# Reordered start-up of the attention phase (two-group layer norm, one PSUM bank per transposed row block), transposed-context split moved to the vector engine, and one loop driver with peeled iterations

A Trainium2 kernel in raw Bass, reviewed for correctness before it was run.

## The reference

~~~python
import numpy as np
import jax
import jax.numpy as jnp
def _softmax(x, axis=-1):
    return jax.nn.softmax(x, axis=axis)
def _gelu(x):
    return jax.nn.gelu(x, approximate=True)
def _silu(x):
    return jax.nn.silu(x)
def _sigmoid(x):
    return jax.nn.sigmoid(x)
def _layernorm(x, axis=-1, eps=1e-05):
    m = jnp.mean(x, axis=axis, keepdims=True)
    v = jnp.var(x, axis=axis, keepdims=True)
    return (x - m) / jnp.sqrt(v + eps)
def _scatter_add(tgt, idx, src, axis=0):
    return tgt.at[idx].add(src)
def _segment_sum(src, seg, n):
    return jax.ops.segment_sum(src, seg, n)
kernel_name = 'mk_xattn_ffn_d1_seqx_r4_c0eb26'
def setup_inputs(seed: int=0):
    np.random.seed(seed)
    _w = jnp.asarray
    def _rec_inputs():
        import jax
        import jax.numpy as jnp
        _rk = jax.random.key(seed)
        x = -0.0003929 + 0.9999 * jax.random.normal(jax.random.fold_in(_rk, 1), (8, 112, 512), jnp.float32)
        _lenS = 112 - jax.random.randint(jax.random.fold_in(_rk, 7), (8,), 0, max(1, 112 // 4) + 1, jnp.int32)
        _lenS2 = 375 - jax.random.randint(jax.random.fold_in(_rk, 8), (8,), 0, max(1, 375 // 4) + 1, jnp.int32)
        _ctx_1024P = jax.random.normal(jax.random.fold_in(_rk, 11), (8, 16, 256), jnp.float32)
        _ctx_1024c = jax.random.dirichlet(jax.random.fold_in(_rk, 511), 0.3 * jnp.ones((16,), jnp.float32), (8, 375))
        _ctx_1024t = jnp.einsum('bsk,bkd->bsd', _ctx_1024c, _ctx_1024P)
        _ctx_1024t = _ctx_1024t * jax.lax.rsqrt(jnp.mean(jnp.square(_ctx_1024t)) + 1e-12) * 0.953939
        ctx_1024 = 0.000227908 + 0.99994 * (_ctx_1024t + 0.3 * jax.random.normal(jax.random.fold_in(_rk, 611), (8, 375, 256), jnp.float32))
        return (x, ctx_1024)
    x, ctx_1024 = _rec_inputs()
    def _L0_xattn_setup():
        import jax, jax.numpy as jnp
        import numpy as np
        EPS = 1e-05
        def rmsnorm(x, g, eps=EPS):
            var = jnp.mean(jnp.square(x), axis=-1, keepdims=True)
            return x * jax.lax.rsqrt(var + eps) * g
        key = jax.random.key(seed)
        ks = jax.random.split(key, 8)
        B, Sq, Skv = (2, 1024, 128)
        dim, cdim, H, D = (512, 256, 16, 128)
        inner = H * D
        s = lambda f: 1.0 / np.sqrt(f)
        return {'hidden_states': jax.random.normal(ks[0], (B, Sq, dim), jnp.float32), 'encoder_hidden_states': jax.random.normal(ks[1], (B, Skv, cdim), jnp.float32), 'Wq': jax.random.normal(ks[2], (dim, inner), jnp.float32) * s(dim), 'Wk': jax.random.normal(ks[3], (cdim, inner), jnp.float32) * s(cdim), 'Wv': jax.random.normal(ks[4], (cdim, inner), jnp.float32) * s(cdim), 'Wo': jax.random.normal(ks[5], (inner, dim), jnp.float32) * s(inner), 'gq': jnp.ones((D,), jnp.float32), 'gk': jnp.ones((D,), jnp.float32)}
    _L0_xattn_all = _L0_xattn_setup()
    _L0_xattn_in = {k: v for k, v in _L0_xattn_all.items() if k in ('Wq', 'Wk', 'Wv', 'Wo', 'gq', 'gk')}
    del _L0_xattn_all
    def _L0_ffn_setup():
        import jax, jax.numpy as jnp
        import numpy as np
        Q = 127.0
        def _round_ste(v):
            return v + jax.lax.stop_gradient(jnp.round(v) - v)
        def quantize_rowwise(x):
            absmax = jnp.max(jnp.abs(x), axis=1, keepdims=True)
            q = jnp.clip(_round_ste(x * (Q / absmax)), -Q, Q)
            return (q, absmax)
        def quantize_global(w):
            absmax = jnp.max(jnp.abs(w))
            q = jnp.clip(_round_ste(w * (Q / absmax)), -Q, Q)
            return (q, absmax)
        def int8_matmul_dequant_bias(a_q, b_q_t, state_a, state_b, bias):
            acc = jnp.matmul(a_q, b_q_t)
            return acc * (state_a * state_b / (Q * Q)) + bias
        key = jax.random.key(seed)
        k1, k2, k3, k4, k5 = jax.random.split(key, 5)
        B, S, D, H = (4, 512, 512, 2048)
        x = jax.random.normal(k1, (B, S, D), dtype=jnp.float32)
        W1 = jax.random.normal(k2, (H, D), dtype=jnp.float32) * (1.0 / np.sqrt(D))
        B1 = jax.random.normal(k3, (H,), dtype=jnp.float32) * 0.02
        W2 = jax.random.normal(k4, (D, H), dtype=jnp.float32) * (1.0 / np.sqrt(H))
        B2 = jax.random.normal(k5, (D,), dtype=jnp.float32) * 0.02
        return {'x': x, 'W1': W1, 'B1': B1, 'W2': W2, 'B2': B2}
    _L0_ffn_all = _L0_ffn_setup()
    _L0_ffn_in = {k: v for k, v in _L0_ffn_all.items() if k in ('W1', 'B1', 'W2', 'B2')}
    del _L0_ffn_all
    return {'x': x, 'ctx_1024': ctx_1024, 'L0_xattn_Wq': _L0_xattn_in['Wq'], 'L0_xattn_Wk': _L0_xattn_in['Wk'], 'L0_xattn_Wv': _L0_xattn_in['Wv'], 'L0_xattn_Wo': _L0_xattn_in['Wo'], 'L0_xattn_gq': _L0_xattn_in['gq'], 'L0_xattn_gk': _L0_xattn_in['gk'], 'L0_ffn_W1': _L0_ffn_in['W1'], 'L0_ffn_B1': _L0_ffn_in['B1'], 'L0_ffn_W2': _L0_ffn_in['W2'], 'L0_ffn_B2': _L0_ffn_in['B2']}
def reference(x, ctx_1024, L0_xattn_Wq, L0_xattn_Wk, L0_xattn_Wv, L0_xattn_Wo, L0_xattn_gq, L0_xattn_gk, L0_ffn_W1, L0_ffn_B1, L0_ffn_W2, L0_ffn_B2):
    import jax
    import jax.numpy as jnp
    def _L0_xattn_ref(hidden_states, encoder_hidden_states, Wq, Wk, Wv, Wo, gq, gk):
        import jax, jax.numpy as jnp
        import numpy as np
        EPS = 1e-05
        def rmsnorm(x, g, eps=EPS):
            var = jnp.mean(jnp.square(x), axis=-1, keepdims=True)
            return x * jax.lax.rsqrt(var + eps) * g
        B, Sq, _ = hidden_states.shape
        Skv = encoder_hidden_states.shape[1]
        D = gq.shape[0]
        H = Wq.shape[1] // D
        scale = 1.0 / np.sqrt(D)
        q = (hidden_states @ Wq).reshape(B, Sq, H, D)
        k = (encoder_hidden_states @ Wk).reshape(B, Skv, H, D)
        v = (encoder_hidden_states @ Wv).reshape(B, Skv, H, D)
        q = rmsnorm(q, gq)
        k = rmsnorm(k, gk)
        scores = jnp.einsum('bqhd,bkhd->bhqk', q, k) * scale
        attn = jax.nn.softmax(scores, axis=-1)
        out = jnp.einsum('bhqk,bkhd->bqhd', attn, v)
        out = out.reshape(B, Sq, H * D)
        return out @ Wo
    def _L0_ffn_ref(x, W1, B1, W2, B2):
        import jax, jax.numpy as jnp
        import numpy as np
        Q = 127.0
        def _round_ste(v):
            return v + jax.lax.stop_gradient(jnp.round(v) - v)
        def quantize_rowwise(x):
            absmax = jnp.max(jnp.abs(x), axis=1, keepdims=True)
            q = jnp.clip(_round_ste(x * (Q / absmax)), -Q, Q)
            return (q, absmax)
        def quantize_global(w):
            absmax = jnp.max(jnp.abs(w))
            q = jnp.clip(_round_ste(w * (Q / absmax)), -Q, Q)
            return (q, absmax)
        def int8_matmul_dequant_bias(a_q, b_q_t, state_a, state_b, bias):
            acc = jnp.matmul(a_q, b_q_t)
            return acc * (state_a * state_b / (Q * Q)) + bias
        X1 = x.reshape(-1, x.shape[-1])
        X1_q, sX1 = quantize_rowwise(X1)
        W1_q, sW1 = quantize_global(W1)
        X2_pre = int8_matmul_dequant_bias(X1_q, W1_q.T, sX1, sW1, B1)
        X2 = jax.nn.gelu(X2_pre, approximate=True)
        X2_q, sX2 = quantize_rowwise(X2)
        W2_q, sW2 = quantize_global(W2)
        out = int8_matmul_dequant_bias(X2_q, W2_q.T, sX2, sW2, B2)
        return out.reshape(*x.shape[:-1], -1)
    x = x + _L0_xattn_ref(_layernorm(x, axis=-1), ctx_1024, L0_xattn_Wq, L0_xattn_Wk, L0_xattn_Wv, L0_xattn_Wo, L0_xattn_gq, L0_xattn_gk)
    x = x + _L0_ffn_ref(_layernorm(x, axis=-1), L0_ffn_W1, L0_ffn_B1, L0_ffn_W2, L0_ffn_B2)
    return x
_drawn_inputs = setup_inputs
def setup_inputs(seed=0):
    import zlib
    import numpy as np
    out = dict(_drawn_inputs(seed))
    spreads = {'L0_xattn_gq': (1.0, 0.2), 'L0_xattn_gk': (1.0, 0.2)}
    factors = {'L0_ffn_B2': 3.974}
    for name, (base, spread) in spreads.items():
        noise = np.random.default_rng([zlib.crc32(name.encode()), seed]).standard_normal(out[name].shape)
        drawn = base * np.exp(spread * noise) if base else spread * noise
        out[name] = jnp.asarray(drawn.astype(out[name].dtype))
    for name, factor in factors.items():
        out[name] = (out[name] * factor).astype(out[name].dtype)
    return out
~~~

## The kernel before

This version passed the check below.

Parts that the change does not touch are left out, as marked.

~~~python
from contextlib import ExitStack
import concourse.bass as bass
from concourse import mybir
from concourse.alu_op_type import AluOpType as ALU
ACT = mybir.ActivationFunctionType
AX = mybir.AxisListType
F32 = mybir.dt.float32
F32R = mybir.dt.float32r
BF16 = mybir.dt.bfloat16
P = 128
B, SQ, SKV = 8, 112, 375
D, CD, H, DH, F = 512, 256, 16, 128, 2048
TOK = B * SQ
NT = TOK // P
G = 2
NG = H // G
NB = 4
NI = NG * B // NB
HT = NB * SQ
KT, CT = D // P, CD // P
KC = 3
KP = SKV // KC
WCH = 2 * D * F // (P * 1024)
SK = SKV + 1
GROUPS = (range(0, 4), range(4, NT))
EPS = 1e-5
QMAX = 127.0
MAGIC = 1.5 * 2.0 ** 23
LN_EXP_TABLES = 6
PRODUCTS = ((0, 0), (0, 1), (1, 0))
def wait(eng, sem, value):
    if isinstance(value, int) and value <= 0:
        return
    eng.wait_ge(sem, value)
def settle(eng, sem):
    eng.sem_inc(sem, 1)
def steps(it):
    return [(it, b) for b in range(1, NB)] + [(it + 1, 0)]
def run(eng, step):
    step(0, 0)
    for it, b in steps(0):
        step(it, b)
    with eng.Fori(1, NI - 1) as i:
        for it, b in steps(i):
            step(it, b)
    for it, b in steps(NI - 1) + [(NI, 1), (NI, 2)]:
        step(it, b)
def by_halves(eng, step):
    step(0, 0, 0)
    for half in range(2):
        first = half * NG
        for it, b in steps(first):
            step(it, b, half if it == first else None)
        with eng.Fori(first + 1, first + NG - 1) as i:
            for it, b in steps(i):
                step(it, b, None)
        for it, b in steps(first + NG - 1):
            step(it, b, 1 if (it, b) == (NG, 0) else None)
    step(NI, 1, None)
def lives(it, b, lag):
    return not isinstance(it, int) or 0 <= it * NB + b - lag < NI * NB
def first_of(it, value):
    return isinstance(it, int) and it == value
class Chain:
    def __init__(self, eng, sem):
        self.eng, self.sem, self.n = eng, sem, 0
    def __call__(self, ins):
        self.n += 1
        ins.then_inc(self.sem, 1)
        self.eng.wait_ge(self.sem, self.n)
def attention(nc, ctx, x, ctx_t, ctx_r, wq, wk, wv, wo, gq, gk, w12, shared):
    Y = shared.Y
    def sb(name, shape, dt=F32):
        return ctx.enter_context(nc.sbuf_tensor(name, shape, dt))
    def halves(name, shape):
        return [sb(name + part, shape, F32R) for part in ("_hi", "_lo")]
    def sem(name):
        return ctx.enter_context(nc.semaphore(name))
# ... lines 79 to 87 left out
    CTX = halves("CTX", [P, NB, KC, CD])
    WQ = halves("WQ", [P, KT, G * DH])
    WK = halves("WK", [P, CT, G * DH])
    WV = halves("WV", [P, CT, G * DH])
    WO = halves("WO", [P, G, D])
# ... lines 93 to 96 left out
    Q = halves("Q", [P, G, HT])
    qf = sb("qf", [P, G, HT])
    qr = sb("qr", [P, G, HT])
    O = halves("O", [P, G, HT])
    K = [halves(f"K{s}", [P, G, SK]) for s in range(2)]
    ksq = sb("ksq", [P, G, SK])
    KSQ = halves("KSQ", [P, G, SK])
    kr = sb("kr", [P, G, SK])
    prob = [sb(f"prob{s}", [P, G, SK]) for s in range(2)]
    small = [sb(f"small{s}", [P, 4, G]) for s in range(2)]
    PT = [halves(f"PT{s}", [P, KC, G * SQ]) for s in range(2)]
    PC = halves("PC", [P, CT, G, HT])
    kps = [ctx.enter_context(nc.psum_tensor(f"kps{h}", [P, 512], F32)) for h in range(G)]
    sps = [ctx.enter_context(nc.psum_tensor(f"sps{h}", [P, 512], F32)) for h in range(G)]
    xps = [ctx.enter_context(nc.psum_tensor(f"xps{h}", [P, 512], F32)) for h in range(2)]
    tps = ctx.enter_context(nc.psum_tensor("tps", [P, 512], F32))
    cps = ctx.enter_context(nc.psum_tensor("cps", [P, 512], F32))
    d_x = [sem(f"d_x{j}") for j in range(NT)]
    d_g, d_a, d_b, d_ct, d_c = (sem(n) for n in ("d_g", "d_a", "d_b", "d_ct", "d_c"))
    s_const, s_eps, s_dve, s_act = sem("s_const"), sem("s_eps"), sem("s_dve"), sem("s_act")
    s_xn, s_xt, s_xh, s_xl = sem("s_xn"), sem("s_xt"), sem("s_xh"), sem("s_xl")
    s_mv, s_rt, s_g = sem("s_mv"), sem("s_rt"), sem("s_g")
    s_wa, s_wb, s_ct, s_c = sem("s_wa"), sem("s_wb"), sem("s_ct"), sem("s_c")
    p_q, p_k, p_n, p_s, p_t, p_c, p_qn, p_o, p_y = (
        sem(n) for n in ("p_q", "p_k", "p_n", "p_s", "p_t", "p_c", "p_qn", "p_o", "p_y"))
    a_qf, a_lnq, a_rq, a_qhi, a_sq, a_khi, a_ln, a_rk, a_exp, a_pthi, a_pchi, a_ohi = (
        sem(n) for n in ("a_qf", "a_lnq", "a_rq", "a_qhi", "a_sq", "a_khi", "a_ln", "a_rk", "a_exp", "a_pthi",
                         "a_pchi", "a_ohi"))
    v_qn, v_qlo, v_klo, v_max, v_nb, v_rs, v_pn, v_ptlo, v_pclo, v_olo, v_y = (
        sem(n) for n in ("v_qn", "v_qlo", "v_klo", "v_max", "v_nb", "v_rs", "v_pn", "v_ptlo", "v_pclo", "v_olo", "v_y"))
    n_pool, n_dve = sem("n_pool"), sem("n_dve")
    g_qs, g_ks = sem("g_qs"), sem("g_ks")
    d_wm, v_wm, v_wred = sem("d_wm"), sem("v_wm"), sem("v_wred")
    x_rows = x.rearrange("(j p) d -> p j d", p=P)
    wq_v = wq.rearrange("(k p) (g n) -> p k g n", p=P, n=G * DH)
    wk_v = wk.rearrange("(k p) (g n) -> p k g n", p=P, n=G * DH)
    wv_v = wv.rearrange("(k p) (g n) -> p k g n", p=P, n=G * DH)
    wo_v = wo.rearrange("(g h p) n -> p g h n", p=P, h=G)
    ctx_t_v = ctx_t.rearrange("b (k p) s -> b p k s", p=P)
    ctx_r_v = ctx_r.rearrange("b (c p) d -> b p c d", p=KP)
    block = ctx.enter_context(nc.Block())
    @block.sync
    def _(sp):
        for j in range(NT):
            sp.dma_start(Y[:, j * D:(j + 1) * D], x_rows[:, j, :]).then_inc(d_x[j], 16)
        sp.dma_start(g[:, 0:1], gq.rearrange("(p a) -> p a", a=1)).then_inc(d_g, 16)
        sp.dma_start(g[:, 1:2], gk.rearrange("(p a) -> p a", a=1)).then_inc(d_g, 16)
        a4 = raw_a[:, :].rearrange("p (k n) -> p k n", k=KT)
        a2 = raw_a[:, :].rearrange("p (h n) -> p h n", h=G)
        b2 = raw_b[:, :].rearrange("p (k n) -> p k n", k=CT)
        sp.dma_start(b2, wk_v[:, :, 0, :]).then_inc(d_b, 16)
        sp.dma_start(a4, wq_v[:, :, 0, :]).then_inc(d_a, 16)
        def context(n):
            wait(sp, s_ct, 2 * n)
            sp.dma_start(raw_ct[:, :, :], ctx_t_v[n]).then_inc(d_ct, 16)
            wait(sp, s_c, 2 * n)
            sp.dma_start(raw_c[0:KP, :, :], ctx_r_v[n]).then_inc(d_c, 16)
        def weights(it, b):
            before, after = (it + (NG - 1)) % NG, (it + 1) % NG
            if b == 0:
                wait(sp, s_wb, 4 * it)
                sp.dma_start(b2, wv_v[:, :, before, :]).then_inc(d_b, 16)
            if b == 1:
                wait(sp, s_wa, 4 * it)
                sp.dma_start(a2, wo_v[:, before, :, :]).then_inc(d_a, 16)
            if b == 2:
                wait(sp, s_wa, 4 * it + 2)
                sp.dma_start(a4, wq_v[:, :, after, :]).then_inc(d_a, 16)
                wait(sp, v_wm, it + 1)
                if first_of(it, NI - 1):
                    wait(sp, p_q, G * NI)
                    for c in range(WCH // 2):
                        sp.dma_start(shared.W1[:, c * 1024:(c + 1) * 1024], w12[c]).then_inc(shared.d_w1, 16)
                else:
                    sp.dma_start(wst[:, :], w12[it + 1]).then_inc(d_wm, 16)
            if b == 3:
                wait(sp, s_wb, 4 * it + 2)
                sp.dma_start(b2, wk_v[:, :, after, :]).then_inc(d_b, 16)
                if first_of(it, NI - 1):
                    wait(sp, p_k, G * NB * NI)
                    sp.dma_start(shared.X[:, :, :], x_rows).then_inc(shared.d_x, 16)
        def step(it, b, half):
            if half is not None:
                context(half * NB + b)
            if first_of(it, 0) and b == 1:
                sp.dma_start(wst[:, :], w12[0]).then_inc(d_wm, 16)
            if first_of(it, 0) and b < 2 or first_of(it, NI) and b > 1:
                return
            weights(it, b)
        by_halves(sp, step)
    @block.gpsimd
    def _(pool):
        pool.memset(eps[:, :], EPS).then_inc(s_eps, 1)
        pool.memset(ident[:, :], 0.0).then_inc(s_const, 1)
        pool.memset(ones[:, :].bitcast(F32), 1.0).then_inc(s_const, 1)
        pool.wait_ge(s_const, 1)
        pool.affine_select(out=ident[:, :], in_=ident[:, :], compare_op=ALU.not_equal, fill=1.0, base=0,
                           pattern=[[-1, P]], channel_multiplier=1).then_inc(s_const, 1)
        def split(raw, hi, lo, sem_, done):
            settle(pool, n_pool)
            pool.tensor_scalar(hi, raw, 1.0, 0.0, ALU.mult, ALU.add).then_inc(sem_, 1)
            wait(pool, sem_, done + 1)
            pool.tensor_tensor(lo, raw, hi.bitcast(F32), ALU.subtract).then_inc(sem_, 1)
        def flat(t):
            return t[:, :, :].rearrange("p a b -> p (a b)")
        def split_ctx_t(half, b):
            n = half * NB + b
            wait(pool, d_ct, 16 * (n + 1))
            if half:
                wait(pool, p_k, G * (NB * (NG - 1) + b + 1))
            split(flat(raw_ct), CTXT[0][:, b].rearrange("p a b -> p (a b)"),
                  CTXT[1][:, b].rearrange("p a b -> p (a b)"), s_ct, 2 * n)
        def split_ctx(half, b):
            n = half * NB + b
            wait(pool, d_c, 16 * (n + 1))
            if half:
                wait(pool, p_c, NB * (NG - 1) + b + 1)
            split(raw_c[0:KP].rearrange("p a b -> p (a b)"), CTX[0][0:KP, b].rearrange("p a b -> p (a b)"),
                  CTX[1][0:KP, b].rearrange("p a b -> p (a b)"), s_c, 2 * n)
        def q_squares(it):
            for h in range(G):
                wait(pool, a_qf, G * it + h + 1)
                split(qr[:, h, :], Q[0][:, h, :], Q[1][:, h, :], g_qs, 4 * it + 2 * h)
        def k_squares(it, b):
            t = it * NB + b
            for h in range(G):
                wait(pool, a_sq, G * t + h + 1)
                wait(pool, p_n, G * t + (h + 1 - G))
                split(ksq[:, h, :], KSQ[0][:, h, :], KSQ[1][:, h, :], g_ks, 4 * t + 2 * h)
        def split_wv(it):
            wait(pool, d_b, 16 * (2 * it + 1))
            split(raw_b[:, :], flat(WV[0]), flat(WV[1]), s_wb, 4 * it)
        def split_wo(it):
            wait(pool, d_a, 16 * (2 * it + 1))
            split(raw_a[:, :], flat(WO[0]), flat(WO[1]), s_wa, 4 * it)
        def split_wq(it):
            wait(pool, d_a, 16 * (2 * it + 2))
            split(raw_a[:, :], flat(WQ[0]), flat(WQ[1]), s_wa, 4 * it + 2)
        def split_wk(it):
            wait(pool, d_b, 16 * (2 * it + 2))
            wait(pool, p_k, G * NB * it + G * NB)
            split(raw_b[:, :], flat(WK[0]), flat(WK[1]), s_wb, 4 * it + 2)
        def step(it, b, half=None):
            if lives(it, b, 0):
                if half is not None and (half, b) != (0, 0):
                    split_ctx_t(half, b)
                if b == 0:
                    q_squares(it)
                k_squares(it, b)
                if half is not None:
                    split_ctx(half, b)
            if b == 0 and not first_of(it, 0):
                if first_of(it, NI):
                    wait(pool, p_o, G * (NI - 1))
                split_wv(it)
            if b == 1 and not first_of(it, 0):
                if first_of(it, NI):
                    wait(pool, p_y, 4 * (NI - 1))
                split_wo(it)
            if b == 2 and lives(it, b, 0):
                split_wq(it)
            if b == 3:
                split_wk(it)
                if first_of(it, NI - 1):
                    for n in range(2):
                        pool.wait_ge(v_wred, n + 1)
                        pool.partition_all_reduce(shared.wall[:, n:n + 1], wred[:, n:n + 1], P,
                                                  bass.bass_isa.ReduceOp.max).then_inc(shared.s_wall, 1)
        pool.wait_ge(d_b, 16)
        split(raw_b[:, :], flat(WK[0]), flat(WK[1]), s_wb, 0)
        split_ctx_t(0, 0)
        pool.wait_ge(d_a, 16)
        split(raw_a[:, :], flat(WQ[0]), flat(WQ[1]), s_wa, 0)
        by_halves(pool, step)
    @block.tensor
    def _(pe):
        def transposes_of_x():
            pe.wait_ge(s_const, 3)
            for j in range(NT):
                pe.wait_ge(s_xn, j + 1)
                wait(pe, s_xl, j - 1)
                for k in range(KT):
                    ins = pe.transpose(xps[j % 2][:, k * P:(k + 1) * P],
                                       Y[:, j * D + k * P:j * D + (k + 1) * P], ident[:, :])
                ins.then_inc(s_xt, 1)
        def q_projection(it):
            if first_of(it, 0):
                pe.wait_ge(s_xl, NT)
                pe.wait_ge(s_wa, 2)
            else:
                pe.wait_ge(s_wa, 4 * it)
                pe.wait_ge(a_lnq, G * it)
                wait(pe, v_olo, G * (it - 1))
            col = (it // NG) * HT
            for h in range(G):
                n = 0
                for k in range(KT):
                    for st, mo in PRODUCTS:
                        ins = pe.matmul(xps[h][:, 0:HT], WQ[st][:, k, h * DH:(h + 1) * DH],
                                        XT[mo][:, k, bass.ds(col, HT)], start=(n == 0), stop=(n == 3 * KT - 1))
                        n += 1
                ins.then_inc(p_q, 1)
        def k_projection(it, b):
            t = it * NB + b
            if b == 0:
                pe.wait_ge(s_wb, 2 if isinstance(it, int) and it == 0 else 4 * it)
            pe.wait_ge(s_ct, 2 * NB * (it // NG) + 2 * b + 2)
            for h in range(G):
                wait(pe, a_ln, G * t + (h + 1 - G))
                n = 0
                for k in range(CT):
                    for st, mo in PRODUCTS:
                        ins = pe.matmul(kps[h][:, 0:SK], WK[st][:, k, h * DH:(h + 1) * DH],
                                        CTXT[mo][:, b, k, :], start=(n == 0), stop=(n == 3 * CT - 1))
                        n += 1
                ins.then_inc(p_k, 1)
        def scores(it, t, b, h):
            s = b % 2
            if b == 0 and h == 0:
                pe.wait_ge(v_qlo, G * it + G)
            pe.wait_ge(v_klo, G * t + h + 1)
# ... lines 318 to 336 left out
        def prob_ctx(it, t, b, cc):
            s = b % 2
            if cc == 0:
                pe.wait_ge(v_ptlo, G * t + G)
                pe.wait_ge(s_c, 2 * NB * (it // NG) + 2 * b + 2)
                wait(pe, v_pclo, t)
            n = 0
# ... lines 344 to 357 left out
        def v_projection(i):
            pe.wait_ge(s_wb, 4 * i + 6)
            pe.wait_ge(v_pclo, NB * i + NB)
            pe.wait_ge(a_lnq, G * min(i + 2, NI) if isinstance(i, int) else G * i + 2 * G)
            pe.wait_ge(v_y, 4 * i + 1)
            for h in range(G):
                n = 0
# ... lines 365 to 370 left out
        def o_projection(i):
            pe.wait_ge(s_wa, 4 * i + 6)
            pe.wait_ge(v_olo, G * i + G)
            pe.wait_ge(a_lnq, G * min(i + 3, NI) if isinstance(i, int) else G * i + 3 * G)
            for oc in range(D // P):
                if oc >= 2:
                    pe.wait_ge(v_y, 4 * i + oc)
                n = 0
                for h in range(G):
# ... lines 380 to 383 left out
                ins.then_inc(p_y, 1)
        def step(it, b):
            t = it * NB + b
            new, two, three = lives(it, b, 0), lives(it, b, 2), lives(it, b, 3)
# ... lines 388 to 401 left out
            if three:
                prob_ctx(it if b == 3 else it - 1, t - 3, (b - 3) % NB, 0)
            if b == 0 and new:
                q_norms(it)
            if three:
                prob_ctx(it if b == 3 else it - 1, t - 3, (b - 3) % NB, 1)
            if b == 0 and not (first_of(it, 0) or first_of(it, 1)):
                o_projection(it - 2)
        transposes_of_x()
        run(pe, step)
        v_projection(NI - 1)
        o_projection(NI - 1)
    @block.scalar
    def _(act):
        act.add_instruction(mybir.InstLoadActFuncSet(
            name=nc.get_next_instruction_name(), engine=mybir.EngineType.Activation,
            act_func_set_id=LN_EXP_TABLES, ins=[], outs=[]))
        act.wait_ge(s_eps, 1)
        act.wait_ge(s_mv, 1)
        act.activation(rstd[:, 0, :], mv[:, :, 1], ACT.Ln, bias=eps[:, :]).then_inc(s_act, 1)
        act.wait_ge(s_act, 1)
        act.activation(rstd[:, 1, :], rstd[:, 0, :], ACT.Exp, scale=-0.5).then_inc(s_act, 1)
        act.wait_ge(s_g, 1)
        for j in range(NT):
            act.wait_ge(s_xt, j + 1)
            act.activation(XT[0][:, :, j * P:(j + 1) * P], xps[j % 2][:, :].rearrange("p (k n) -> p k n", k=KT),
                           ACT.Copy).then_inc(s_xh, 1)
        def q_evacuate(it):
            for h in range(G):
                act.wait_ge(p_q, G * it + h + 1)
                wait(act, v_qlo, G * it + (h + 1 - G))
                act.activation(qr[:, h, :], xps[h][:, 0:HT], ACT.Square)
                act.activation(qf[:, h, :], xps[h][:, 0:HT], ACT.Copy, scale=g[:, 2:3]).then_inc(a_qf, 1)
        def q_norm(it):
            for h in range(G):
                act.wait_ge(p_qn, G * it + h + 1)
                act.activation(qr[:, h, :], xps[h][:, 0:HT], ACT.Ln, bias=eps[:, :], scale=1.0 / DH)\
                   .then_inc(a_lnq, 1)
            for h in range(G):
                act.wait_ge(a_lnq, G * it + h + 1)
                act.activation(qr[:, h, :], qr[:, h, :], ACT.Exp, scale=-0.5).then_inc(a_rq, 1)
        def q_high(it):
            for h in range(G):
                act.wait_ge(v_qn, G * it + h + 1)
                act.activation(Q[0][:, h, :], qf[:, h, :], ACT.Copy).then_inc(a_qhi, 1)
        def k_evacuate(it, b):
            t, s = it * NB + b, b % 2
            for h in range(G):
                act.wait_ge(p_k, G * t + h + 1)
                wait(act, g_ks, 4 * t + (2 * h + 2 - 4))
                act.activation(ksq[:, h, :], kps[h][:, 0:SK], ACT.Square).then_inc(a_sq, 1)
                if isinstance(it, int) and t < 2:
                    pass
                else:
                    act.wait_ge(p_s, G * t + (h + 1 - 2 * G))
                act.activation(K[s][0][:, h, :], kps[h][:, 0:SK], ACT.Copy).then_inc(a_khi, 1)
        def k_norm_ln(t, h):
            act.wait_ge(p_n, G * t + h + 1)
# ... lines 460 to 462 left out
        def k_norm_exp(t, h):
            act.wait_ge(a_ln, G * t + h + 1)
            act.activation(kr[0:SQ, h, :], kr[0:SQ, h, :], ACT.Exp, scale=-0.5).then_inc(a_rk, 1)
        def exponentials(t, b):
            s = b % 2
# ... lines 468 to 472 left out
        def prob_high(t, b, h):
# ... lines 474 to 477 left out
            act.activation(PT[s][0][0:KP, :, h * SQ:(h + 1) * SQ],
                           tps[0:KP, 0:KC * SQ].rearrange("p (c n) -> p c n", c=KC), ACT.Copy).then_inc(a_pthi, 1)
        def prob_ctx_high(t, b):
            act.wait_ge(p_c, t + 1)
# ... lines 482 to 484 left out
        def o_high(i):
            for h in range(G):
                act.wait_ge(p_o, G * i + h + 1)
                act.activation(O[0][:, h, :], xps[h][:, 0:HT], ACT.Copy).then_inc(a_ohi, 1)
        def step(it, b):
            t = it * NB + b
            new, one, two = lives(it, b, 0), lives(it, b, 1), lives(it, b, 2)
# ... lines 492 to 511 left out
            if lives(it, b, 3):
                prob_ctx_high(t - 3, (b - 3) % NB)
            if b == 0 and new:
                q_high(it)
            if first_of(it, NI) and b == 1:
                act.wait_ge(shared.s_wsc, 1)
                act.wait_ge(shared.d_w1, 16 * (WCH // 2))
                round_weights(act, shared, shared.W1[:, 0:2048], 0)
        run(act, step)
        o_high(NI - 1)
        for c in range(1, 4):
            round_weights(act, shared, shared.W1[:, c * 2048:(c + 1) * 2048], 0)
    @block.vector
    def _(dve):
        link = Chain(dve, s_dve)
        for j in range(NT):
            dve.wait_ge(d_x[j], 16)
            link(dve.bn_stats(stats[:, j, :], Y[:, j * D:(j + 1) * D]))
            ins = dve.bn_aggr(mv[:, j, :], stats[:, j, :])
        ins.then_inc(s_mv, 1)
        dve.wait_ge(d_g, 32)
        link(dve.tensor_tensor(g[:, 3:4], g[:, 0:1], g[:, 1:2], ALU.mult))
        dve.tensor_scalar(g[:, 2:3], g[:, 3:4], float(DH) ** -0.5, None, ALU.mult).then_inc(s_g, 1)
        dve.wait_ge(s_act, 2)
        newton(dve, link, rstd, mv[:, :, 1])
        for j in range(NT):
            dve.tensor_scalar(Y[:, j * D:(j + 1) * D], Y[:, j * D:(j + 1) * D], mv[:, j, 0:1], rstd[:, 1, j:j + 1],
                              ALU.subtract, ALU.mult).then_inc(s_xn, 1)
        for j in range(NT):
            dve.wait_ge(s_xh, j + 1)
            dve.tensor_tensor(XT[1][:, :, j * P:(j + 1) * P], xps[j % 2][:, :].rearrange("p (k n) -> p k n", k=KT),
                              XT[0][:, :, j * P:(j + 1) * P].bitcast(F32), ALU.subtract).then_inc(s_xl, 1)
        dve.wait_ge(s_xt, NT)
        dve.memset(Y[:, :], 0.0).then_inc(v_y, 1)
        def weight_factors():
            wsc = shared.wsc
            dve.wait_ge(shared.s_wall, 2)
            dve.tensor_scalar(wsc[:, 2:4], shared.wall[:, :], 1.0 / (QMAX * QMAX), None, ALU.mult)
            link(dve.reciprocal(wsc[:, 0:2], shared.wall[:, :]))
            dve.tensor_scalar(wsc[:, 0:2], wsc[:, 0:2], QMAX, None, ALU.mult).then_inc(shared.s_wsc, 1)
        def chunk_max(c):
            dve.wait_ge(d_wm, 16 * c + 16)
            settle(dve, n_dve)
            dve.tensor_reduce(wmax[:, bass.ds(c, 1)], wst[:, :], AX.X, ALU.max, apply_absolute_value=True)\
               .then_inc(v_wm, 1)
        def q_normed(it, h):
            dve.wait_ge(a_rq, G * it + h + 1)
            dve.tensor_tensor(qf[:, h, :], qf[:, h, :], qr[:, h, :], ALU.mult).then_inc(v_qn, 1)
        def q_low(it, h):
            dve.wait_ge(a_qhi, G * it + h + 1)
            dve.tensor_tensor(Q[1][:, h, :], qf[:, h, :], Q[0][:, h, :].bitcast(F32), ALU.subtract).then_inc(v_qlo, 1)
        def k_low(t, b):
            s = b % 2
# ... lines 565 to 568 left out
        def score_max(t, b):
# ... lines 570 to 579 left out
            dve.wait_ge(v_max, G * t + G)
            dve.tensor_scalar(small[s][0:SQ, 1, :], small[s][0:SQ, 0, :], -1.0, None, ALU.mult).then_inc(v_nb, 1)
        def normalise(t, b):
            s = b % 2
# ... lines 584 to 586 left out
            for h in range(G):
                dve.tensor_scalar(prob[s][0:SQ, h, 0:SKV], prob[s][0:SQ, h, 0:SKV], small[s][0:SQ, 3, h:h + 1],
                                  None, ALU.mult).then_inc(v_pn, 1)
        def prob_low(t, b, h):
            s = b % 2
            dve.wait_ge(a_pthi, G * t + h + 1)
            dve.tensor_tensor(PT[s][1][0:KP, :, h * SQ:(h + 1) * SQ],
                              tps[0:KP, 0:KC * SQ].rearrange("p (c n) -> p c n", c=KC),
                              PT[s][0][0:KP, :, h * SQ:(h + 1) * SQ].bitcast(F32), ALU.subtract).then_inc(v_ptlo, 1)
        def prob_ctx_low(t, b):
            dve.wait_ge(a_pchi, t + 1)
            dve.tensor_tensor(PC[1][:, :, :, b * SQ:(b + 1) * SQ],
                              cps[:, 0:CT * G * SQ].rearrange("p (c h n) -> p c h n", c=CT, h=G),
                              PC[0][:, :, :, b * SQ:(b + 1) * SQ].bitcast(F32), ALU.subtract).then_inc(v_pclo, 1)
        def o_low(i):
            for h in range(G):
# ... lines 603 to 605 left out
        def y_add(i, oc):
            dve.wait_ge(p_y, 4 * i + oc + 1)
            dve.wait_ge(v_y, 4 * i + oc + 1)
            out = Y[:, bass.ds(oc * TOK + (i // NG) * HT, HT)]
            dve.tensor_tensor(out, out, xps[oc % 2][:, 0:HT], ALU.add).then_inc(v_y, 1)
        def step(it, b):
            t = it * NB + b
# ... lines 613 to 615 left out
            if one:
                score_max(t - 1, (b - 1) % NB)
            if b == 3 and not first_of(it, 0):
                o_low(it - 1)
            if new:
                k_low(t, b)
            if one:
                normalise(t - 1, (b - 1) % NB)
            if two:
                prob_low(t - 2, (b - 2) % NB, 1)
            if lives(it, b, 3):
                prob_ctx_low(t - 3, (b - 3) % NB)
            if b == 1 and new:
                chunk_max(it)
            if first_of(it, NI - 1) and b == 2:
                dve.wait_ge(v_wm, WCH)
                for n in range(2):
                    dve.tensor_reduce(wred[:, n:n + 1], wmax[:, n * WCH // 2:(n + 1) * WCH // 2], AX.X, ALU.max)\
                       .then_inc(v_wred, 1)
            if first_of(it, NI) and b == 0:
                weight_factors()
            if b == 0:
                summed = not (first_of(it, 0) or first_of(it, 1))
                for oc in range(D // P):
                    if new and oc < G:
                        q_normed(it, oc)
                    if summed:
                        y_add(it - 2, oc)
                    if new and oc < G:
                        q_low(it, oc)
        run(dve, step)
        o_low(NI - 1)
        finish_w1(dve, shared, 0)
        for oc in range(D // P):
            y_add(NI - 1, oc)
def newton(dve, link, r, var):
    link(dve.tensor_scalar(r[:, 3, :], var, EPS, -0.5, ALU.add, ALU.mult))
    link(dve.tensor_tensor(r[:, 2, :], r[:, 1, :], r[:, 1, :], ALU.mult))
    link(dve.tensor_tensor(r[:, 2, :], r[:, 2, :], r[:, 3, :], ALU.mult))
    link(dve.tensor_scalar(r[:, 2, :], r[:, 2, :], 1.5, None, ALU.add))
    link(dve.tensor_tensor(r[:, 1, :], r[:, 1, :], r[:, 2, :], ALU.mult))
def round_weights(act, shared, w, n):
    act.activation(w, w, ACT.Copy, bias=MAGIC, scale=shared.wsc[:, n:n + 1]).then_inc(shared.s_round, 1)
def finish_w1(eng, shared, c):
    eng.wait_ge(shared.s_round, c + 1)
    w = shared.W1[:, c * 2048:(c + 1) * 2048]
    if eng.engine == mybir.EngineType.Activation:
# ... lines 663 to 666 left out
def ffn(nc, ctx, w12, b1, b2, out, shared):
    Y, X, wsc = shared.Y, shared.X, shared.wsc
    def sb(name, shape, dt=F32):
        return ctx.enter_context(nc.sbuf_tensor(name, shape, dt))
    def sem(name):
        return ctx.enter_context(nc.semaphore(name))
    FT = F // P
    NC = F // 512
# ... lines 675 to 692 left out
    acc = ctx.enter_context(nc.psum_tensor("acc", [P, NC, 512], F32))
    tp = [ctx.enter_context(nc.psum_tensor(f"tp{s}", [P, 512], F32)) for s in range(3)]
    yps = ctx.enter_context(nc.psum_tensor("yps", [P, 512], F32))
# ... lines 696 to 705 left out
    def _(sp):
        for c in range(4):
            for n in (2 * c, 2 * c + 1):
                sp.dma_start(W2[:, n * 1024:(n + 1) * 1024], w12[WCH // 2 + n]).then_inc(d_w2[c], 16)
        sp.dma_start(B1[:, :], b1.rearrange("(a f) -> a f", a=1).to_broadcast([P, F])).then_inc(d_b, 16)
        sp.dma_start(B2[:, :], b2.rearrange("(a f) -> a f", a=1).to_broadcast([P, D])).then_inc(d_b, 16)
        for j in range(NT):
            sp.wait_ge(s_fin, j + 1)
# ... lines 714 to 777 left out
    def _(act):
        for c in range(1, 4):
            finish_w1(act, shared, c)
        for n, js in enumerate(GROUPS):
            js = slice(js[0], js[-1] + 1)
            act.wait_ge(s_mv, n + 1)
            act.activation(rstd[:, 0, js], mv[:, js, 1], ACT.Ln, bias=eps[:, :]).then_inc(s_act, 1)
            act.wait_ge(s_act, 2 * n + 1)
            act.activation(rstd[:, 1, js], rstd[:, 0, js], ACT.Exp, scale=-0.5).then_inc(s_act, 1)
        def round_w2(c):
            act.wait_ge(d_w2[c], 32)
# ... lines 789 to 828 left out
    def _(dve):
        link = Chain(dve, s_dve)
        def add_attention(j):
            dve.wait_ge(s_yt, j + 1)
            dve.tensor_tensor(X[:, j, :], X[:, j, :], tp[j % 3][:, :], ALU.add).then_inc(s_x1, 1)
        def row_stats(j):
            dve.wait_ge(s_x1, j + 1)
            dve.bn_stats(stats[:, j, :], X[:, j, :]).then_inc(s_stats, 1)
        def row_norms(js):
            r = slice(js[0], js[-1] + 1)
            newton(dve, link, rstd[:, :, r], mv[:, r, 1])
            for j in js:
                dve.tensor_scalar(xn[:, j, :], X[:, j, :], mv[:, j, 0:1], rstd[:, 1, j:j + 1],
                                  ALU.subtract, ALU.mult).then_inc(s_xn2, 1)
        def row_factors(js):
            r = slice(js[0], js[-1] + 1)
            for j in js:
# ... lines 846 to 849 left out
            link(dve.reciprocal(amax[:, 1, r], amax[:, 0, r]))
            dve.tensor_scalar(amax[:, 1, r], amax[:, 1, r], QMAX, None, ALU.mult).then_inc(s_factor, 1)
        def quantise(js):
            for j in js:
                dve.wait_ge(s_xr, j + 1)
                dve.tensor_scalar(xq[:, j, :], xn[:, j, :], MAGIC, None, ALU.subtract).then_inc(s_xq, 1)
        dve.wait_ge(shared.d_x, 16)
        for js in GROUPS:
            for j in js:
# ... lines 859 to 862 left out
            for j in js:
                dve.wait_ge(s_stats, j + 1)
                ins = dve.bn_aggr(mv[:, j, :], stats[:, j, :])
            ins.then_inc(s_mv, 1)
        def finish_w2(c):
            dve.wait_ge(shared.s_round, 4 + c + 1)
            dve.tensor_scalar(W2q[:, 4 * c:4 * c + 4, :].rearrange("p a b -> p (a b)"),
                              W2[:, c * 2048:(c + 1) * 2048], MAGIC, None, ALU.subtract).then_inc(s_wq2, 1)
        dve.wait_ge(s_act, 2)
        row_norms(GROUPS[0])
        row_factors(GROUPS[0])
        dve.wait_ge(s_act, 4)
        row_norms(GROUPS[1])
        quantise(GROUPS[0])
# ... lines 877 to 879 left out
        quantise(GROUPS[1])
        dve.wait_ge(d_b, 32)
        def dequantise(j):
            for c in range(NC):
# ... lines 884 to 886 left out
                dve.scalar_tensor_tensor(out=h[j % 2][:, c * 512:(c + 1) * 512], in0=acc[:, c, :],
                                         scalar=amax[:, 2, j:j + 1], in1=B1[:, c * 512:(c + 1) * 512],
                                         op0=ALU.mult, op1=ALU.add).then_inc(s_h, 1)
        def hidden_scale(j):
            dve.wait_ge(s_gelu, j + 1)
            link(dve.tensor_reduce(hmax[:, 0, j:j + 1], h[j % 2][:, :], AX.X, ALU.max, apply_absolute_value=True))
            link(dve.tensor_scalar(hmax[:, 2, j:j + 1], hmax[:, 0, j:j + 1], wsc[:, 3:4], None, ALU.mult))
            link(dve.reciprocal(hmax[:, 3, j:j + 1], hmax[:, 0, j:j + 1]))
            dve.tensor_scalar(hmax[:, 1, j:j + 1], hmax[:, 3, j:j + 1], QMAX, None, ALU.mult).then_inc(s_hs, 1)
        def hidden_round(j):
            dve.wait_ge(s_hr, j + 1)
            wait(dve, s_ht, 4 * j)
            dve.tensor_scalar(hq[:, :], h[j % 2][:, :], MAGIC, None, ALU.subtract).then_inc(s_hq, 1)
        def scale_output(j):
            dve.wait_ge(s_o, j + 1)
            wait(dve, s_fin, j)
            dve.scalar_tensor_tensor(out=y2[:, :], in0=yps[:, :], scalar=hmax[:, 2, j:j + 1], in1=B2[:, :],
                                     op0=ALU.mult, op1=ALU.add).then_inc(s_y2, 1)
        def finish(j):
            dve.wait_ge(s_y2, j + 1)
            dve.tensor_tensor(X[:, j, :], X[:, j, :], y2[:, :], ALU.add).then_inc(s_fin, 1)
        dequantise(0)
        finish_w2(2)
# ... lines 910 to 925 left out
class Shared:
    def __init__(self, nc, ctx):
        def sb(name, shape, dt=F32):
            return ctx.enter_context(nc.sbuf_tensor(name, shape, dt))
# ... lines 930 to 942 left out
        self.d_w1, self.d_x, self.s_wall, self.s_wsc, self.s_round, self.s_wq1 = (
            ctx.enter_context(nc.semaphore(n)) for n in ("d_w1", "d_x_again", "s_wall", "s_wsc", "s_round", "s_wq1"))
    @staticmethod
    def region(nc, ctx, name, words):
        base = (nc.sbuf_base + 31) // 32 * 32
        ctx.enter_context(nc.sbuf_tensor(name, [P, words], F32))
        def place(part, word, shape, dt):
            return nc.alloc_sbuf_tensor_at(part, shape, dt, offset=base + 4 * word)
        return place
def build(nc, x, ctx_t, ctx_r, wq, wk, wv, wo, gq, gk, w12, b1, b2, out):
    with ExitStack() as both:
        shared = Shared(nc, both)
# ... lines 955 to 958 left out
def kernel(**inputs):
# ... lines 960 to 976 left out
    args = [nc.dram_tensor(k, v.shape, mybir.dt.from_np(v.dtype), kind="ExternalInput").ap()
            for k, v in arrays.items()]
    args.append(nc.dram_tensor("out_0", (TOK, D), F32, kind="ExternalOutput").ap())
# ... lines 980 to 983 left out
~~~

## The change

The change shortens the start of the attention phase. Row statistics and normalisation run in two groups as in the FFN, each of the seven transposed row blocks gets its own idle PSUM bank, and the first query projection starts once the four row blocks it reads are split. The hi/lo split of the transposed context moves from GPSIMD to the vector engine, one batch ahead of its use, and the second half's split is spread over iterations 7 and 8. A single `run` driver with `PEELED` constant iterations replaces `by_halves`, and the clearing of `Y` moves into the pipeline.

~~~diff
--- before.py
+++ after.py
@@ -21,8 +21,9 @@
 KC = 3
 KP = SKV // KC
 WCH = 2 * D * F // (P * 1024)
 SK = SKV + 1
+PEELED = (NG - 1, NG)
 GROUPS = (range(0, 4), range(4, NT))
 EPS = 1e-5
 QMAX = 127.0
 MAGIC = 1.5 * 2.0 ** 23
@@ -35,29 +36,20 @@
 def settle(eng, sem):
     eng.sem_inc(sem, 1)
 def steps(it):
     return [(it, b) for b in range(1, NB)] + [(it + 1, 0)]
-def run(eng, step):
+def run(eng, step, peeled=()):
     step(0, 0)
-    for it, b in steps(0):
-        step(it, b)
-    with eng.Fori(1, NI - 1) as i:
-        for it, b in steps(i):
+    constant = sorted({0, NI - 1, *peeled})
+    for at, following in zip(constant, constant[1:] + [NI]):
+        for it, b in steps(at):
             step(it, b)
-    for it, b in steps(NI - 1) + [(NI, 1), (NI, 2)]:
-        step(it, b)
-def by_halves(eng, step):
-    step(0, 0, 0)
-    for half in range(2):
-        first = half * NG
-        for it, b in steps(first):
-            step(it, b, half if it == first else None)
-        with eng.Fori(first + 1, first + NG - 1) as i:
-            for it, b in steps(i):
-                step(it, b, None)
-        for it, b in steps(first + NG - 1):
-            step(it, b, 1 if (it, b) == (NG, 0) else None)
-    step(NI, 1, None)
+        if following > at + 1:
+            with eng.Fori(at + 1, following) as i:
+                for it, b in steps(i):
+                    step(it, b)
+    step(NI, 1)
+    step(NI, 2)
 def lives(it, b, lag):
     return not isinstance(it, int) or 0 <= it * NB + b - lag < NI * NB
 def first_of(it, value):
     return isinstance(it, int) and it == value
@@ -110,13 +102,14 @@
     sps = [ctx.enter_context(nc.psum_tensor(f"sps{h}", [P, 512], F32)) for h in range(G)]
     xps = [ctx.enter_context(nc.psum_tensor(f"xps{h}", [P, 512], F32)) for h in range(2)]
     tps = ctx.enter_context(nc.psum_tensor("tps", [P, 512], F32))
     cps = ctx.enter_context(nc.psum_tensor("cps", [P, 512], F32))
+    turned = xps + sps + [tps, cps, kps[0]]
     d_x = [sem(f"d_x{j}") for j in range(NT)]
     d_g, d_a, d_b, d_ct, d_c = (sem(n) for n in ("d_g", "d_a", "d_b", "d_ct", "d_c"))
     s_const, s_eps, s_dve, s_act = sem("s_const"), sem("s_eps"), sem("s_dve"), sem("s_act")
     s_xn, s_xt, s_xh, s_xl = sem("s_xn"), sem("s_xt"), sem("s_xh"), sem("s_xl")
-    s_mv, s_rt, s_g = sem("s_mv"), sem("s_rt"), sem("s_g")
+    s_mv, s_stat, s_g = sem("s_mv"), sem("s_stat"), sem("s_g")
     s_wa, s_wb, s_ct, s_c = sem("s_wa"), sem("s_wb"), sem("s_ct"), sem("s_c")
     p_q, p_k, p_n, p_s, p_t, p_c, p_qn, p_o, p_y = (
         sem(n) for n in ("p_q", "p_k", "p_n", "p_s", "p_t", "p_c", "p_qn", "p_o", "p_y"))
     a_qf, a_lnq, a_rq, a_qhi, a_sq, a_khi, a_ln, a_rk, a_exp, a_pthi, a_pchi, a_ohi = (
@@ -136,20 +129,18 @@
     ctx_r_v = ctx_r.rearrange("b (c p) d -> b p c d", p=KP)
     block = ctx.enter_context(nc.Block())
     @block.sync
     def _(sp):
-        for j in range(NT):
-            sp.dma_start(Y[:, j * D:(j + 1) * D], x_rows[:, j, :]).then_inc(d_x[j], 16)
-        sp.dma_start(g[:, 0:1], gq.rearrange("(p a) -> p a", a=1)).then_inc(d_g, 16)
-        sp.dma_start(g[:, 1:2], gk.rearrange("(p a) -> p a", a=1)).then_inc(d_g, 16)
+        def rows(js):
+            for j in js:
+                sp.dma_start(Y[:, j * D:(j + 1) * D], x_rows[:, j, :]).then_inc(d_x[j], 16)
         a4 = raw_a[:, :].rearrange("p (k n) -> p k n", k=KT)
         a2 = raw_a[:, :].rearrange("p (h n) -> p h n", h=G)
         b2 = raw_b[:, :].rearrange("p (k n) -> p k n", k=CT)
-        sp.dma_start(b2, wk_v[:, :, 0, :]).then_inc(d_b, 16)
-        sp.dma_start(a4, wq_v[:, :, 0, :]).then_inc(d_a, 16)
-        def context(n):
+        def context_t(n):
             wait(sp, s_ct, 2 * n)
             sp.dma_start(raw_ct[:, :, :], ctx_t_v[n]).then_inc(d_ct, 16)
+        def context(n):
             wait(sp, s_c, 2 * n)
             sp.dma_start(raw_c[0:KP, :, :], ctx_r_v[n]).then_inc(d_c, 16)
         def weights(it, b):
             before, after = (it + (NG - 1)) % NG, (it + 1) % NG
@@ -174,17 +165,28 @@
                 sp.dma_start(b2, wk_v[:, :, after, :]).then_inc(d_b, 16)
                 if first_of(it, NI - 1):
                     wait(sp, p_k, G * NB * NI)
                     sp.dma_start(shared.X[:, :, :], x_rows).then_inc(shared.d_x, 16)
-        def step(it, b, half):
-            if half is not None:
-                context(half * NB + b)
+        def step(it, b):
+            for half in range(2):
+                if first_of(it, half * NG):
+                    context(half * NB + b)
+            if first_of(it, 0) and b + 1 < NB:
+                context_t(b + 1)
+            if first_of(it, NG - 1) or first_of(it, NG) and b == 0:
+                context_t(NB + (b - 1) % NB)
             if first_of(it, 0) and b == 1:
                 sp.dma_start(wst[:, :], w12[0]).then_inc(d_wm, 16)
-            if first_of(it, 0) and b < 2 or first_of(it, NI) and b > 1:
-                return
-            weights(it, b)
-        by_halves(sp, step)
+            if not (first_of(it, 0) and b < 2 or first_of(it, NI) and b > 1):
+                weights(it, b)
+        rows(GROUPS[0])
+        sp.dma_start(a4, wq_v[:, :, 0, :]).then_inc(d_a, 16)
+        rows(GROUPS[1])
+        sp.dma_start(b2, wk_v[:, :, 0, :]).then_inc(d_b, 16)
+        context_t(0)
+        sp.dma_start(g[:, 0:1], gq.rearrange("(p a) -> p a", a=1)).then_inc(d_g, 16)
+        sp.dma_start(g[:, 1:2], gk.rearrange("(p a) -> p a", a=1)).then_inc(d_g, 16)
+        run(sp, step, PEELED)
     @block.gpsimd
     def _(pool):
         pool.memset(eps[:, :], EPS).then_inc(s_eps, 1)
         pool.memset(ident[:, :], 0.0).then_inc(s_const, 1)
@@ -198,15 +200,8 @@
             wait(pool, sem_, done + 1)
             pool.tensor_tensor(lo, raw, hi.bitcast(F32), ALU.subtract).then_inc(sem_, 1)
         def flat(t):
             return t[:, :, :].rearrange("p a b -> p (a b)")
-        def split_ctx_t(half, b):
-            n = half * NB + b
-            wait(pool, d_ct, 16 * (n + 1))
-            if half:
-                wait(pool, p_k, G * (NB * (NG - 1) + b + 1))
-            split(flat(raw_ct), CTXT[0][:, b].rearrange("p a b -> p (a b)"),
-                  CTXT[1][:, b].rearrange("p a b -> p (a b)"), s_ct, 2 * n)
         def split_ctx(half, b):
             n = half * NB + b
             wait(pool, d_c, 16 * (n + 1))
             if half:
@@ -235,17 +230,16 @@
         def split_wk(it):
             wait(pool, d_b, 16 * (2 * it + 2))
             wait(pool, p_k, G * NB * it + G * NB)
             split(raw_b[:, :], flat(WK[0]), flat(WK[1]), s_wb, 4 * it + 2)
-        def step(it, b, half=None):
+        def step(it, b):
             if lives(it, b, 0):
-                if half is not None and (half, b) != (0, 0):
-                    split_ctx_t(half, b)
                 if b == 0:
                     q_squares(it)
                 k_squares(it, b)
-                if half is not None:
-                    split_ctx(half, b)
+                for half in range(2):
+                    if first_of(it, half * NG):
+                        split_ctx(half, b)
             if b == 0 and not first_of(it, 0):
                 if first_of(it, NI):
                     wait(pool, p_o, G * (NI - 1))
                 split_wv(it)
@@ -261,28 +255,26 @@
                     for n in range(2):
                         pool.wait_ge(v_wred, n + 1)
                         pool.partition_all_reduce(shared.wall[:, n:n + 1], wred[:, n:n + 1], P,
                                                   bass.bass_isa.ReduceOp.max).then_inc(shared.s_wall, 1)
+        pool.wait_ge(d_a, 16)
+        split(raw_a[:, :], flat(WQ[0]), flat(WQ[1]), s_wa, 0)
         pool.wait_ge(d_b, 16)
         split(raw_b[:, :], flat(WK[0]), flat(WK[1]), s_wb, 0)
-        split_ctx_t(0, 0)
-        pool.wait_ge(d_a, 16)
-        split(raw_a[:, :], flat(WQ[0]), flat(WQ[1]), s_wa, 0)
-        by_halves(pool, step)
+        run(pool, step, PEELED)
     @block.tensor
     def _(pe):
         def transposes_of_x():
             pe.wait_ge(s_const, 3)
             for j in range(NT):
                 pe.wait_ge(s_xn, j + 1)
-                wait(pe, s_xl, j - 1)
                 for k in range(KT):
-                    ins = pe.transpose(xps[j % 2][:, k * P:(k + 1) * P],
+                    ins = pe.transpose(turned[j][:, k * P:(k + 1) * P],
                                        Y[:, j * D + k * P:j * D + (k + 1) * P], ident[:, :])
                 ins.then_inc(s_xt, 1)
         def q_projection(it):
             if first_of(it, 0):
-                pe.wait_ge(s_xl, NT)
+                pe.wait_ge(s_xl, len(GROUPS[0]))
                 pe.wait_ge(s_wa, 2)
             else:
                 pe.wait_ge(s_wa, 4 * it)
                 pe.wait_ge(a_lnq, G * it)
@@ -298,8 +290,10 @@
                 ins.then_inc(p_q, 1)
         def k_projection(it, b):
             t = it * NB + b
             if b == 0:
+                if first_of(it, 0):
+                    pe.wait_ge(s_xl, NT)
                 pe.wait_ge(s_wb, 2 if isinstance(it, int) and it == 0 else 4 * it)
             pe.wait_ge(s_ct, 2 * NB * (it // NG) + 2 * b + 2)
             for h in range(G):
                 wait(pe, a_ln, G * t + (h + 1 - G))
@@ -416,17 +410,19 @@
         act.add_instruction(mybir.InstLoadActFuncSet(
             name=nc.get_next_instruction_name(), engine=mybir.EngineType.Activation,
             act_func_set_id=LN_EXP_TABLES, ins=[], outs=[]))
         act.wait_ge(s_eps, 1)
-        act.wait_ge(s_mv, 1)
-        act.activation(rstd[:, 0, :], mv[:, :, 1], ACT.Ln, bias=eps[:, :]).then_inc(s_act, 1)
-        act.wait_ge(s_act, 1)
-        act.activation(rstd[:, 1, :], rstd[:, 0, :], ACT.Exp, scale=-0.5).then_inc(s_act, 1)
-        act.wait_ge(s_g, 1)
+        for n, js in enumerate(GROUPS):
+            js = slice(js[0], js[-1] + 1)
+            act.wait_ge(s_mv, n + 1)
+            act.activation(rstd[:, 0, js], mv[:, js, 1], ACT.Ln, bias=eps[:, :]).then_inc(s_act, 1)
+            act.wait_ge(s_act, 2 * n + 1)
+            act.activation(rstd[:, 1, js], rstd[:, 0, js], ACT.Exp, scale=-0.5).then_inc(s_act, 1)
         for j in range(NT):
             act.wait_ge(s_xt, j + 1)
-            act.activation(XT[0][:, :, j * P:(j + 1) * P], xps[j % 2][:, :].rearrange("p (k n) -> p k n", k=KT),
+            act.activation(XT[0][:, :, j * P:(j + 1) * P], turned[j][:, :].rearrange("p (k n) -> p k n", k=KT),
                            ACT.Copy).then_inc(s_xh, 1)
+        act.wait_ge(s_g, 1)
         def q_evacuate(it):
             for h in range(G):
                 act.wait_ge(p_q, G * it + h + 1)
                 wait(act, v_qlo, G * it + (h + 1 - G))
@@ -523,27 +519,48 @@
             round_weights(act, shared, shared.W1[:, c * 2048:(c + 1) * 2048], 0)
     @block.vector
     def _(dve):
         link = Chain(dve, s_dve)
-        for j in range(NT):
-            dve.wait_ge(d_x[j], 16)
-            link(dve.bn_stats(stats[:, j, :], Y[:, j * D:(j + 1) * D]))
-            ins = dve.bn_aggr(mv[:, j, :], stats[:, j, :])
-        ins.then_inc(s_mv, 1)
+        def row_stats(js):
+            for j in js:
+                dve.wait_ge(d_x[j], 16)
+                dve.bn_stats(stats[:, j, :], Y[:, j * D:(j + 1) * D]).then_inc(s_stat, 1)
+            for j in js:
+                dve.wait_ge(s_stat, j + 1)
+                ins = dve.bn_aggr(mv[:, j, :], stats[:, j, :])
+            ins.then_inc(s_mv, 1)
+        def row_norms(js):
+            r = slice(js[0], js[-1] + 1)
+            newton(dve, link, rstd[:, :, r], mv[:, r, 1])
+            for j in js:
+                dve.tensor_scalar(Y[:, j * D:(j + 1) * D], Y[:, j * D:(j + 1) * D], mv[:, j, 0:1],
+                                  rstd[:, 1, j:j + 1], ALU.subtract, ALU.mult).then_inc(s_xn, 1)
+        def x_low(js):
+            for j in js:
+                dve.wait_ge(s_xh, j + 1)
+                dve.tensor_tensor(XT[1][:, :, j * P:(j + 1) * P], turned[j][:, :].rearrange("p (k n) -> p k n", k=KT),
+                                  XT[0][:, :, j * P:(j + 1) * P].bitcast(F32), ALU.subtract).then_inc(s_xl, 1)
+        def split_ctx_t(n):
+            dve.wait_ge(d_ct, 16 * (n + 1))
+            if n >= NB:
+                dve.wait_ge(p_k, G * (NB * (NG - 1) + n - NB + 1))
+            hi, lo = (CTXT[s][:, n % NB].rearrange("p a b -> p (a b)") for s in range(2))
+            raw = raw_ct[:, :, :].rearrange("p a b -> p (a b)")
+            dve.tensor_scalar(hi, raw, 1.0, 0.0, ALU.mult, ALU.add).then_inc(s_ct, 1)
+            dve.wait_ge(s_ct, 2 * n + 1)
+            dve.tensor_tensor(lo, raw, hi.bitcast(F32), ALU.subtract).then_inc(s_ct, 1)
+        row_stats(GROUPS[0])
+        row_stats(GROUPS[1])
+        dve.wait_ge(s_act, 2)
+        row_norms(GROUPS[0])
+        dve.wait_ge(s_act, 4)
+        row_norms(GROUPS[1])
+        x_low(GROUPS[0])
+        x_low(GROUPS[1])
+        split_ctx_t(0)
         dve.wait_ge(d_g, 32)
         link(dve.tensor_tensor(g[:, 3:4], g[:, 0:1], g[:, 1:2], ALU.mult))
         dve.tensor_scalar(g[:, 2:3], g[:, 3:4], float(DH) ** -0.5, None, ALU.mult).then_inc(s_g, 1)
-        dve.wait_ge(s_act, 2)
-        newton(dve, link, rstd, mv[:, :, 1])
-        for j in range(NT):
-            dve.tensor_scalar(Y[:, j * D:(j + 1) * D], Y[:, j * D:(j + 1) * D], mv[:, j, 0:1], rstd[:, 1, j:j + 1],
-                              ALU.subtract, ALU.mult).then_inc(s_xn, 1)
-        for j in range(NT):
-            dve.wait_ge(s_xh, j + 1)
-            dve.tensor_tensor(XT[1][:, :, j * P:(j + 1) * P], xps[j % 2][:, :].rearrange("p (k n) -> p k n", k=KT),
-                              XT[0][:, :, j * P:(j + 1) * P].bitcast(F32), ALU.subtract).then_inc(s_xl, 1)
-        dve.wait_ge(s_xt, NT)
-        dve.memset(Y[:, :], 0.0).then_inc(v_y, 1)
         def weight_factors():
             wsc = shared.wsc
             dve.wait_ge(shared.s_wall, 2)
             dve.tensor_scalar(wsc[:, 2:4], shared.wall[:, :], 1.0 / (QMAX * QMAX), None, ALU.mult)
@@ -626,8 +643,15 @@
             if lives(it, b, 3):
                 prob_ctx_low(t - 3, (b - 3) % NB)
             if b == 1 and new:
                 chunk_max(it)
+            if first_of(it, 0) and b + 1 < NB:
+                split_ctx_t(b + 1)
+            if first_of(it, NG - 1) or first_of(it, NG) and b == 0:
+                split_ctx_t(NB + (b - 1) % NB)
+            if first_of(it, 0) and b == 1:
+                dve.wait_ge(s_xt, NT)
+                dve.memset(Y[:, :], 0.0).then_inc(v_y, 1)
             if first_of(it, NI - 1) and b == 2:
                 dve.wait_ge(v_wm, WCH)
                 for n in range(2):
                     dve.tensor_reduce(wred[:, n:n + 1], wmax[:, n * WCH // 2:(n + 1) * WCH // 2], AX.X, ALU.max)\
@@ -642,9 +666,9 @@
                     if summed:
                         y_add(it - 2, oc)
                     if new and oc < G:
                         q_low(it, oc)
-        run(dve, step)
+        run(dve, step, PEELED)
         o_low(NI - 1)
         finish_w1(dve, shared, 0)
         for oc in range(D // P):
             y_add(NI - 1, oc)
~~~

## The check

The check is the build for the chip, then a run in the instruction-level simulator with its race detector on. The run must end, and the outputs must be finite and agree with the reference within bounds. The ways it can end:

A. it passes
B. a data race: two accesses to the same memory (SBUF, PSUM or DRAM) that nothing orders, a PSUM bank conflict among them
C. a semaphore race: a wait that different increments can meet, or an increment or clear that is not ordered with a wait and can change what the wait sees
D. deadlock or hang: instructions wait on each other for ever, whether the build finds the cycle, the simulator stops, or the run times out
E. NaN or inf turns up in an output or on the way
F. wrong values: finite, but they differ from the reference by more than the check allows
G. a read of memory that was never written or still holds another tile's data, or an access out of bounds
H. the build refuses the kernel: no space, an operand or instruction that the hardware rules do not allow, or a check of the builder such as low-precision accumulation
I. the chip stops the program with an error

## The review, before the run

**Loop driver.** For `PEELED = (7, 8)` the constants are 0, 7, 8, 15, with loops over 1..6 and 9..14.
- Step (7,0) runs inside the first loop as `i + 1`, so `first_of` is false there. The guard needs only (7,1), (7,2), (7,3) and (8,0), all constant. They give n = 4, 5, 6, 7.
- (8,0) to (8,3) are constant, so `split_ctx(1, b)` and `context(4 + b)` run once each.
- The extra step (NI,2) does nothing on SP or Pool.
- PE and ACT keep their former sequence.

**PSUM at start-up.** `turned` is xps0, xps1, sps0, sps1, tps, cps, kps0: seven distinct banks for NT = 7, so dropping the `s_xl` wait between transposes is safe.
- The first reuse is `q_projection(0)` into xps0/1. It waits `s_xl >= 4`; DVE counts `s_xl` in order and each count follows `s_xh`, so both readers are done.
- It reads XT columns 0..447, and four blocks cover 0..511.
- kps0 is reused in `k_projection(0, 0)`, which waits `s_xl >= NT`. sps, tps and cps follow later on PE.

**Layer norm.** `s_stat` orders bn_stats before bn_aggr. `s_mv` counts 1 and 2, and `s_act` counts 1..4. ACT waits 1 and 3 between Ln and Exp; DVE waits 2 and 4 before Newton. Group slices of `rstd` and `mv` are disjoint, and the FFN already uses this pattern. ACT's XT copies come before its `s_g` wait, so moving the gain product later makes no cycle.

**raw_ct and CTXT.** SP refills raw_ct after `s_ct >= 2n`, when both DVE reads of batch n-1 are done. DVE waits `d_ct >= 16(n+1)`, and only one such DMA is in flight.
- For n >= 4, DVE waits p_k >= 58, 60, 62, 64. These are `k_projection` at t = 28..31, the last readers of each CTXT slot.
- PE waits s_ct 2, 4, 6, 8 in the first half and 10, 12, 14, 16 in the second. Only DVE now increments `s_ct`.

**Deadlock.** This is the least trusted place, because DVE now feeds PE from the end of its own step. PE (0,1) needs s_ct 4, made in DVE (0,0) after `k_low(0,0)`.
- That needs `a_khi` of t = 0, which ACT's `k_evacuate(0,0)` raises. PE must issue the norms of t = 0 before `k_projection(0,1)`, which itself waits `a_ln` of t = 0.
- ACT must issue `k_evacuate(0,0)` before `q_high(0)`. Otherwise the old kernel would hang, because `q_high(0)` waits for DVE's `q_normed`, which also follows `k_low`.
- SP (0,1) waits s_c 2 from Pool (0,0), and SP (0,2) waits s_c 4 from Pool (0,1). Neither Pool step needs a later DVE split.
- At (7,1), SP needs s_ct 8, then s_wa 28 from Pool (6,2). At (7,2) it needs s_ct 10 from DVE (7,1).
- `chunk_max(7)` uses the DMA issued at SP (6,2). At (8,0), context(4) needs only s_c 8. No cycle appears.

**Y.** The memset at DVE (0,1) waits `s_xt >= NT`, so PE has finished reading. It still makes v_y 1 ahead of the first `y_add` and of `v_projection(0)`. The later `4 * i + oc + 1` counts are unchanged.

**Weights.** Pool splits WQ first, then WK. The d_a, d_b, s_wa and s_wb counts are as before, and so is `weights`.

**Overlay.** X and W1 loads still wait p_k 128 and p_q 32. DVE's last raw_ct and CTXT accesses precede p_k 128 through s_ct 16.

**Numerics and operands.** The split on DVE uses the same two instructions with F32R outputs, and DVE already writes F32R low halves. All operands start at partition 0. The old helper's `settle` is absent, but nothing waits on `n_pool`, and DVE already reads DMA data behind a constant wait in `bn_stats`.

Chances: A 84%, B 4%, C 2%, D 4%, E 1%, F 2%, G 1%, H 2%, I 0%.

Forecast: A

## The result

The version passed the check.

## Which parts matter

Each of these was run through the same check:

- the change without its part at lines 284 to 429 (from `pe.wait_ge(s_xl, NT)`) of the kernel before: read memory that it had not written, or went out of bounds ("RuntimeError: Attempt to read data for sbuf tensor mv (id: 27) accessed memory that's partially uninitialized")
- the change without its part at lines 527 to 646 (from `for j in range(NT):`) of the kernel before: read memory that it had not written, or went out of bounds ("RuntimeError: Attempt to read data for sbuf tensor rstd (id: 28) accessed memory that's partially uninitialized")

## Why

**Grouped layer norm.** This is the part the runs decide.

- DVE's `row_stats` ends in `ins.then_inc(s_mv, 1)` once per group, so `s_mv` reaches 1 with `mv` blocks 0..3 written and 2 with blocks 4..6 written.
- ACT waits `act.wait_ge(s_mv, n + 1)` and reads only the slice `mv[:, js, 1]`. Its two activations per group bring `s_act` to 2 and then 4.
- DVE waits 2 before `row_norms(GROUPS[0])` and 4 before `row_norms(GROUPS[1])`. Each Newton call takes `rstd[:, :, r]`, its own columns.

Both mixed versions failed.

- With the old ACT code (and the old PE waits in the same part), ACT waits `s_mv` for 1 and then reads `mv[:, :, 1]` over all seven blocks. The tool names `mv` as "partially uninitialized".
- With the old DVE code, ACT's first group brings `s_act` to 2, and `newton(dve, link, rstd, mv[:, :, 1])` then reads row 1 of `rstd` over all seven columns, the last three of which are unwritten. The tool names `rstd`.

So the two engines' slices and counts must change together.

**Seven banks.** `turned = xps + sps + [tps, cps, kps[0]]` gives each of the seven row blocks a bank of its own, so the transposes need no `s_xl` wait between them. ACT and DVE read one bank in turn, because DVE waits `s_xh >= j + 1`.

- Reuse of xps and sps is covered by `pe.wait_ge(s_xl, len(GROUPS[0]))`: four blocks, which hold columns 0..511, while `q_projection(0)` reads 0..447.
- tps, cps and kps0 hold blocks 4..6. The full `pe.wait_ge(s_xl, NT)` in `k_projection` at the first trip covers them.
- Without that second wait, the matmul into kps0 would still be held back by `k_projection`'s wait for `s_ct` 2, since DVE issues `split_ctx_t(0)` after `x_low(GROUPS[1])`; whether the race detector accepts that order is not known (not run).

**raw_ct and CTXT.** SP issues transfer n after `s_ct >= 2n`, when both DVE reads of transfer n-1 are done. Both engines use the same guards, so n runs 0, then 1..3 in steps (0,0)..(0,2), then 4..6 in steps (7,1)..(7,3), and 7 in step (8,0).

For n = 4..7 DVE waits `p_k` for 58, 60, 62 and 64. These are the K projections at t = 28..31, the last readers of each slot's old data. PE's waits in the second half are 10, 12, 14 and 16, each met in an earlier DVE step.

Step (7,0) is the trap. It runs as `i + 1` in the loop over 1..6, so `first_of(it, NG - 1)` is false there. Had 6 been peeled too, (7,0) would be constant and `NB + (b - 1) % NB` would be 7. SP would wait for `s_ct` 14 ahead of issuing transfer 4, while DVE would wait for `d_ct` 128. Neither could go on (not run).

**DVE feeding PE.** `k_projection(0, 1)` needs `s_ct` 4, made in DVE step (0,0) after `k_low(0, 0)`. `k_projection(0, 1)` already waits `a_ln` of t = 0, so PE has issued that tile's norm earlier. ACT's `k_evacuate(0, 0)`, for which `k_low(0, 0)` waits, must come before `q_high(0)`, or the old kernel could not have run. The pass agrees.

**Y.** The memset moved to DVE step (0,1) but keeps `dve.wait_ge(s_xt, NT)`, and it still makes `v_y` 1 before `v_projection(0)` and the first `y_add`.

**Not settled.** No run removed the bank list, the context split, the peeling or the moved memset on its own. Those explanations rest on the code and the passing run. Several PE, ACT and DVE step bodies are left out above, so their exact order is inferred.

## On a chip

The pass does not show that the start is faster: by the skill's SBUF page, a single-source fp32 SBUF-to-SBUF vector instruction may take the port pair shared with GPSIMD and block it, so moving the split to DVE could delay GPSIMD's remaining splits. Whether the chip's vector engine rounds the F32R high half as the simulator does rests on nothing shown.

## The review in hindsight

The forecast was right. Two steps carried it. One was the count "`s_mv` counts 1 and 2, and `s_act` counts 1..4" together with disjoint slices, which is the agreement that both partial versions broke. The other was the trace of the peeled steps, which saw that (7,0) "runs inside the first loop as `i + 1`, so `first_of` is false there" and so matched SP's transfers to DVE's splits one for one.

The deadlock argument reached the right conclusion. It used the existing `a_ln` wait and the fact that the old kernel ran to bound the order of lines that are left out.

One step was terse. "sps, tps and cps follow later on PE" leans on the `s_xl >= NT` wait that the sentence before it names for kps0. sps holds blocks 2 and 3 and is covered by `s_xl >= 4`. tps and cps hold blocks 4 and 5 and are covered by the `s_xl >= NT` wait placed in `k_projection`. The conclusion holds, with the order of first uses on PE inferred, since parts of its step are left out.

## What to carry to other kernels

When a single handshake is split into groups, check that every engine on it narrows its slices and raises its counts together: here either side left in its old form read statistics that were not yet written. When the guard of a producer and of its consumer both test for a constant loop index, list which steps are constant and which run inside the loop, and match the transfers to the splits one by one. When idle banks are borrowed at start-up, name for each bank the wait that covers its first reuse.
